# A change to a kernel

A Trainium2 kernel in raw Bass. Each change is traced through the code before it is run; then its result is given, and at the end why.

## The inputs

From the reference program:

~~~python
kernel_name = 'mk_cond_resid_d4_seqx_r8_0f8b9c'
~~~

The reference program's inputs, by name, type and shape:

~~~text
x: float32 [8, 128, 512]
itok_B_0_23: int32 [8]
itok_B_0_15: int32 [8]
itok_B_3_7: int32 [8]
itok_Bx16_0_63: int32 [8, 16]
itok_B_207_1644: int32 [8]
L0_cond_W: float32 [512, 512]
L0_cond_b: float32 [512]
L0_cond_lora_As: float32 [32, 512, 16]
L0_cond_lora_Bs: float32 [32, 16, 512]
L1_cond_weight: float32 [16, 512, 512]
L2_cond_A: float32 [8, 512, 16]
L2_cond_B: float32 [8, 16, 512]
L3_cond_Wq: float32 [4096, 512]
L3_cond_Wk: float32 [1024, 512]
L3_cond_Wv: float32 [1024, 512]
L3_cond_Wo: float32 [512, 4096]
L3_cond_q_norm_w: float32 [128]
L3_cond_k_norm_w: float32 [128]
L3_cond_k_cache: float32 [64, 32, 8, 128]
L3_cond_v_cache: float32 [64, 32, 8, 128]
~~~

## The kernel

This version passes the check below. Parts that the changes do not touch are left out, as marked.

~~~python
from contextlib import ExitStack
import numpy as np
import concourse.bass as bass
from concourse import mybir
ALU = mybir.AluOpType
ACT = mybir.ActivationFunctionType
F32 = mybir.dt.float32
F32R = mybir.dt.float32r
I32 = mybir.dt.int32
P = 128
B = 8
HID = 512
KT = HID // P
RANK = 16
SLOTS0, SLOTS1, SLOTS2 = 32, 16, 8
HQ, HK, D = 32, 8, 128
GROUP = HQ // HK
PAGES, PSIZE, NPP = 64, 32, 16
CACHE = NPP * PSIZE
CCH = CACHE // P
CH = CCH + 1
KEYS = CACHE + P
ROWS_PER_PAGE = PSIZE // CCH
UNITS = HK * B
WQKV = GROUP * D + 2 * D
WCOLS = KT * WQKV + GROUP * HID
WCH = WCOLS // B
AHEAD = B + 1
BLOCK = 32
NB = P // BLOCK
THETA = 10000.0
EPS = 1e-06
SCALE = 1.0 / float(np.sqrt(D))
LORA_SCALE = 2.0
NEG = -1e30
TWO_PI = 2.0 * np.pi
TURN_A = 6.28125
TURN_B = float(np.float32(np.round((TWO_PI - TURN_A) * 2.0**21) / 2.0**21))
TURN_C = float(TWO_PI - TURN_A - TURN_B)
ROUND_MAGIC = 1.5 * 2.0**23
PI_BELOW = float(np.nextafter(np.float32(np.pi), np.float32(0.0)))
def build(nc, x, x_t, ids0, ids1, ids2, table, lens, w0_t, bias0, lora_a, lora_b, w1_t, w2_b, w2_a,
          w_qkvo, q_norm, k_norm, k_rows, v_rows, inv_freq, row_in_table, ident_in, out):
    ctx = ExitStack()
    with ctx:
        def sem(name):
            return ctx.enter_context(nc.semaphore(name))
        def sb(name, shape, dt=F32, scope=ctx):
            return scope.enter_context(nc.sbuf_tensor(name, shape, dt))
        def pb(name, shape, scope=ctx):
            return scope.enter_context(nc.psum_tensor(name, shape, F32))
        w_hi = sb("w_hi", [P, 2, WCOLS], F32R)
        w_lo = sb("w_lo", [P, 2, WCOLS], F32R)
        w_raw = sb("w_raw", [P, 2, WCH])
# ... lines 55 to 59 left out
        ident = sb("ident", [P, P])
# ... lines 61 to 65 left out
        k_raw = sb("k_raw", [P, CCH * D])
# ... lines 67 to 69 left out
        xt_dram = nc.dram_tensor("xt_split", [B, P, 2, HID], F32).ap()
        w_raw_in = sem("w_raw_in")
        w_split = sem("w_split")
        w_rounded = sem("w_rounded")
# ... lines 74 to 76 left out
        def w_home(chunk):
            return ((chunk >> 3) & 1) * WCOLS + (chunk & 7) * WCH
        w_hi_flat = w_hi[:, :, :].rearrange("p s c -> p (s c)")
        w_lo_flat = w_lo[:, :, :].rearrange("p s c -> p (s c)")
        def weight_high(copy, chunk, raw):
            return copy(w_hi_flat[:, bass.ds(w_home(chunk), WCH)], raw)
        def weight_low(chunk, raw):
            hi = w_hi_flat[:, bass.ds(w_home(chunk), WCH)]
            lo = w_lo_flat[:, bass.ds(w_home(chunk), WCH)]
            return nc.gpsimd.tensor_tensor(lo, raw, hi.bitcast(F32), ALU.subtract)
        with ExitStack() as p1:
            def slot(s):
                return s % 2
# ... lines 90 to 136 left out
            def psem(name):
                return ctx.enter_context(nc.semaphore(name))
# ... lines 139 to 153 left out
            def one(t, at):
                return t[bass.ds(at, 1)].rearrange("a p k r -> p (a k) r") if len(t.shape) == 4 else t[bass.ds(at, 1)].rearrange("a p c -> (a p) c")
        with ExitStack() as p2:
            rot_a = sb("rot_a", [P, GROUP + 1, D], scope=p2)
            rot_b = sb("rot_b", [P, GROUP + 1, D], scope=p2)
            rot = sb("rot", [P, GROUP + 1, D], scope=p2)
            key_sum = sb("key_sum", [P, D], scope=p2)
# ... lines 161 to 165 left out
            kt_hi = sb("kt_hi", [P, 2 * KEYS], F32R, scope=p2)
            kt_lo = sb("kt_lo", [P, 2 * KEYS], F32R, scope=p2)
# ... lines 168 to 170 left out
            v_new = sb("v_new", [P, D], scope=p2)
            prob = sb("prob", [P, GROUP, KEYS], scope=p2)
            blocks = sb("blocks", [P, NB, CH, GROUP, BLOCK], scope=p2)
            prob_t = sb("prob_t", [P, NB, CH, GROUP, BLOCK], scope=p2)
            ot_hi = sb("ot_hi", [P, GROUP * P], F32R, scope=p2)
            ot_lo = sb("ot_lo", [P, GROUP * P], F32R, scope=p2)
            mask = sb("mask", [P, KEYS], scope=p2)
            low = sb("low", [P, GROUP], scope=p2)
            total = sb("total", [P, GROUP], scope=p2)
            inv = sb("inv", [P, GROUP], scope=p2)
# ... lines 181 to 187 left out
            def psem(name):
                return ctx.enter_context(nc.semaphore(name))
# ... lines 190 to 199 left out
            blocks_turned = psem("blocks_turned")
            pt_in = [psem(f"pt_in_{j}") for j in range(NB)]
            pv_done, ot_hi_out, ot_lo_out = psem("pv_done"), psem("ot_hi_out"), psem("ot_lo_out")
            out_proj, y_added, out_in = psem("out_proj"), psem("y_added"), psem("out_in")
            MIDDLE = KEYS - (512 - P)
            CUTS = ((KEYS - MIDDLE, KEYS), (0, KEYS - MIDDLE)), ((0, MIDDLE), (MIDDLE, KEYS))
            def keys_of(kt, u, lo, hi):
                return kt[:, bass.ds((u & 1) * KEYS + lo, hi - lo)]
            PAIR = 2 * P
            def next_value(u):
                return v_next[:, bass.ds((u & 1) * D, D)]
            def score_slot(h):
                return P + (h % 2) * KEYS
            with nc.Block() as block:
                @block.sync
                def _(sp):
# ... lines 216 to 273 left out
                    def next_input(u):
                        sp.wait_ge(kv_proj, u)
                        sp.nop(nofuse=True)
                        sp.dma_start(x_s[:, :, :].bitcast(F32), xt_dram[bass.ds(u & 7, 1), :, :, :].rearrange("a p s c -> p (a s) c")).then_inc(x_s_in, 16)
                    def place_blocks(n, first=False):
                        sp.wait_ge(blocks_turned, GROUP * (n + 1))
                        sp.nop(nofuse=True)
                        if not first:
                            sp.wait_ge(pv_done, 2 * n)
                        sp.nop(nofuse=True)
                        for a in range(NB):
                            for j in range(NB):
                                sp.dma_start(prob_t[j * BLOCK:(j + 1) * BLOCK, a, :, :, :].rearrange("p c h q -> p (c h q)"),
                                             blocks[a * BLOCK:(a + 1) * BLOCK, j, :, :, :].rearrange("p c h q -> p (c h q)")).then_inc(pt_in[j], 16)
                    def store_out(u):
                        sp.wait_ge(y_added, u + 1)
                        sp.nop(nofuse=True)
                        sp.dma_start(out[bass.ds(u & 7, 1), :, :].rearrange("a p c -> p (a c)"),
                                     y[:, bass.ds(u & 7, 1), :].rearrange("p a c -> p (a c)")).then_inc(out_in, 16)
                    def step(n, inputs, weights, finished, first=False):
                        if inputs:
                            next_input(n + 2)
                        if weights:
                            sp.wait_ge(w_split, n + AHEAD)
                            sp.nop(nofuse=True)
                            sp.dma_start(w_raw[:, 0, :], w_qkvo[bass.ds(n + AHEAD, 1), :, :].rearrange("a p c -> p (a c)")).then_inc(w_raw_in, 16)
                        place_blocks(n, first)
                        if finished:
                            store_out(n - 2)
                    sp.wait_ge(xt_stored, 32)
                    next_input(1)
                    sp.wait_ge(xt_stored, 16 * B)
                    step(0, True, True, False, first=True)
                    with sp.Fori(1, UNITS - AHEAD) as n:
                        step(n, True, True, False)
                    with sp.Fori(UNITS - AHEAD, UNITS - B + 2) as n:
                        step(n, True, False, False)
                    with sp.Fori(UNITS - B + 2, UNITS - 2) as n:
                        step(n, True, False, True)
# ... lines 313 to 318 left out
                def _(pool):
                    steps = [0]
                    def step(ins):
                        steps[0] += 1
                        ins.then_inc(pool_step, 1)
                        pool.wait_ge(pool_step, steps[0])
# ... lines 325 to 391 left out
                    def next_keys(u):
                        pool.wait_ge(kc_turned, u)
                        gather(u, k_row, k_row_set, k_raw, k_rows, k_in)
                    def next_values(u):
                        pool.wait_ge(pv_done, 2 * u)
                        gather(u, v_row, v_row_set, v_raw, v_rows, v_in)
                    def sum_queries(u, first=False):
                        pool.wait_ge(q_rotated, u + 1)
                        if not first:
                            pool.wait_ge(rot_turned, u)
                        nc.gpsimd.tensor_tensor(rot[:, 0:GROUP, :], rot_a[:, 0:GROUP, :], rot_b[:, 0:GROUP, :], ALU.add).then_inc(q_summed, 1)
                    def norm_factors(u):
                        pool.wait_ge(var_done, u + 1)
                        nc.gpsimd.tensor_tensor(rstd[:, :], var[:, :], neg_half[:, :], ALU.pow).then_inc(rstd_done, 1)
                    def move_new_value(u, values):
                        pool.wait_ge(vn_out, u + 1)
                        if values:
                            pool.wait_ge(pv_done, 2 * u)
                        pool.nop(nofuse=True)
                        nc.gpsimd.tensor_copy(v_new[:, :], next_value(u)).then_inc(vn_moved, 1)
                    def step(n, weights, keys, values, last):
                        if weights:
                            pool.wait_ge(w_rounded, n + AHEAD + 1)
                            weight_low(n + AHEAD, w_raw[:, 0, :]).then_inc(w_split, 1)
                        if not last:
                            sum_queries(n + 1)
                            norm_factors(n + 1)
                        if keys:
                            next_keys(n + 2)
                        move_new_value(n, values)
                        if values:
                            next_values(n)
                    sum_queries(0, first=True)
                    norm_factors(0)
                    next_keys(1)
                    step(0, True, True, False, False)
                    with pool.Fori(1, UNITS - AHEAD) as n:
                        step(n, True, True, True, False)
                    with pool.Fori(UNITS - AHEAD, UNITS - 2) as n:
                        step(n, False, True, True, False)
                    step(UNITS - 2, False, False, True, False)
                    step(UNITS - 1, False, False, True, True)
                @block.scalar
                def _(act):
                    def copy(dst, src):
                        return nc.scalar.activation(dst, src, ACT.Copy)
# ... lines 438 to 453 left out
                    def second_turned(e, first=False):
                        act.wait_ge(t2_done, e + 1)
                        if not first:
                            act.wait_ge(h2_done, e)
                        copy(x2t[:, :], ps_t2[:, :]).then_inc(t2_out, 1)
# ... lines 459 to 463 left out
                    def third_turned(e, first=False):
                        act.wait_ge(t3_done, e + 1)
                        if not first:
                            act.wait_ge(xt_stored, 16 * e)
                        copy(x3t[:, 0, :], ps_t3[:, :]).then_inc(t3_hi, 1)
                    def store(e):
                        act.wait_ge(t3_lo, e + 1)
                        act.dma_start(one(xt_dram, e), x3t[:, :, :].bitcast(F32)).then_inc(xt_stored, 16)
# ... lines 472 to 504 left out
                    def copy(dst, src):
                        return nc.scalar.activation(dst, src, ACT.Copy)
                    def square(src, h):
                        nc.scalar.activation(junk[:, h, :], src, ACT.Square, accum_out=sq[:, h:h + 1]).then_inc(sq_done, 1)
                    def query_squares(u, heads, first=False):
                        act.wait_ge(q_rotated, u + 1)
                        if not first:
                            act.wait_ge(var_done, u)
                        for h in heads:
                            square(ps_q[:, h * D:(h + 1) * D], h)
                    def key_squares(u):
                        act.wait_ge(kv_proj, u + 1)
                        square(ps_kv[:, 0:D], GROUP)
                    def scale_key(u):
                        act.wait_ge(key_summed, u + 1)
                        act.wait_ge(rstd_done, u + 1)
                        nc.scalar.activation(rot[:, GROUP, :], key_sum[:, :], ACT.Copy, scale=rstd[:, GROUP:GROUP + 1]).then_inc(key_scaled, 1)
                    def cached_high(u, first=False):
                        act.wait_ge(kc_turned, u + 1)
                        if not first:
                            act.wait_ge(scores, GROUP * (u - 1))
                        copy(keys_of(kt_hi, u, 0, CACHE), ps_x[:, :]).then_inc(kc_hi_out, 1)
                    def rotated_high(u):
                        act.wait_ge(rot_turned, u + 1)
                        copy(qt_hi[:, :], ps_q[:, :])
                        copy(keys_of(kt_hi, u, CACHE, KEYS), ps_kv[:, 2 * D:3 * D]).then_inc(qt_hi_out, 1)
                    def out_high(u, pair, first=False):
                        act.wait_ge(pv_done, 2 * u + pair + 1)
                        if not first:
                            act.wait_ge(out_proj, u)
                        copy(ot_hi[:, pair * PAIR:(pair + 1) * PAIR], ps_o[pair][:, 0:PAIR]).then_inc(ot_hi_out, 1)
                    def new_value(u, first=False):
                        if not first:
                            act.wait_ge(vn_moved, u - 1)
                        copy(next_value(u), ps_kv[:, D:2 * D]).then_inc(vn_out, 1)
                    def exps(n, h):
                        act.wait_ge(low_done, GROUP * n + h + 1)
                        nc.scalar.activation(prob[:, h, :], prob[:, h, :], ACT.Exp, bias=low[:, h:h + 1], scale=-1.0,
                                             accum_out=total[:, h:h + 1]).then_inc(exp_done, 1)
                    def normalize(n, h):
                        act.wait_ge(inv_done, GROUP * n + h + 1)
                        nc.scalar.activation(prob[:, h, :], prob[:, h, :], ACT.Copy, scale=inv[:, h:h + 1]).then_inc(prob_done, 1)
                    def step(n, last, first=False, second=False):
                        exps(n, 0)
                        exps(n, 1)
                        normalize(n, 0)
                        normalize(n, 1)
                        if not last:
                            query_squares(n + 1, range(GROUP))
                            key_squares(n + 1)
                            new_value(n + 1, first=first)
                            cached_high(n + 1, first=first)
                        exps(n, 2)
                        if not first:
                            out_high(n - 1, 0, first=second)
                        exps(n, 3)
                        if not last:
                            scale_key(n + 1)
                        normalize(n, 2)
                        if not first:
                            out_high(n - 1, 1, first=second)
                        if not last:
                            rotated_high(n + 1)
                        normalize(n, 3)
                    store(B - 2)
                    second_turned(B - 1)
                    query_squares(0, range(GROUP), first=True)
                    key_squares(0)
                    new_value(0, first=True)
                    second_low_rank(B - 1)
                    cached_high(0, first=True)
                    scale_key(0)
                    rotated_high(0)
                    third_turned(B - 1)
                    store(B - 1)
                    step(0, False, first=True)
                    step(1, False, second=True)
                    with act.Fori(2, UNITS - 1) as n:
                        step(n, False)
                    step(UNITS - 1, True)
                    out_high(UNITS - 1, 0)
                    out_high(UNITS - 1, 1)
                @block.tensor
                def _(pe):
                    def turn(dst, src, done):
                        for k in range(KT):
                            mm = nc.tensor.transpose(dst[:, k * P:(k + 1) * P], src[:, k * P:(k + 1) * P], ident[:, :])
                        mm.then_inc(done, 1)
# ... lines 593 to 631 left out
                    def layer_2_out(e, at):
                        pe.wait_ge(h2_out, e + 1)
                        nc.tensor.matmul(ps_l2[:, :], h2[:, :], a2[:, at, :], start=True, stop=True).then_inc(l2_done, 1)
# ... lines 635 to 672 left out
                    def weight_rows(unit, at, size):
                        home = ((unit >> 3) & 1) * WCOLS + at
                        return w_hi_flat[:, bass.ds(home, size)], w_lo_flat[:, bass.ds(home, size)]
# ... lines 676 to 682 left out
                    def project_queries(u, first=False):
                        pe.wait_ge(x_s_in, 16 * (u + 1))
                        if not first:
                            pe.wait_ge(w_split, ((u >> 3) << 3) + B)
                            pe.wait_ge(qt_lo_out, u)
                        project(ps_q[:, :], u, 0, GROUP * D).then_inc(q_proj, 1)
                    def project_new_key(u, first=False):
                        if not first:
                            pe.wait_ge(vn_out, u)
                        project(ps_kv[:, 0:2 * D], u, GROUP * D, 2 * D).then_inc(kv_proj, 1)
                    def turn_cached(u, added=None):
                        if added is not None:
                            pe.wait_ge(y_added, added)
                        pe.wait_ge(k_in, 16 * (u + 1))
                        for c in range(CCH):
                            mm = nc.tensor.transpose(ps_x[:, c * P:(c + 1) * P], k_raw[:, c * D:(c + 1) * D], ident[:, :])
                        mm.then_inc(kc_turned, 1)
                    def turn_rotated(u):
                        pe.wait_ge(q_summed, u + 1)
                        pe.wait_ge(key_scaled, u + 1)
                        for h in range(GROUP):
                            nc.tensor.transpose(ps_q[:, h * P:(h + 1) * P], rot[:, h, :], ident[:, :])
                        nc.tensor.transpose(ps_kv[:, 2 * D:3 * D], rot[:, GROUP, :], ident[:, :]).then_inc(rot_turned, 1)
                    def score_pair(n, pair):
                        pe.wait_ge(low_done, GROUP * n + 2 * pair)
                        heads = 2 * pair, 2 * pair + 1
                        def part(h, piece):
                            lo, hi = CUTS[h % 2][piece]
                            q = qt_hi[:, h * P:(h + 1) * P], qt_lo[:, h * P:(h + 1) * P]
                            return three(ps_s[:, score_slot(h) + lo:score_slot(h) + hi], q,
                                         (keys_of(kt_hi, n, lo, hi), keys_of(kt_lo, n, lo, hi)), True, True)
                        for h in heads:
                            part(h, 0)
                        for h in heads:
                            part(h, 1).then_inc(scores, 1)
                    def values(u, first=False):
                        pe.wait_ge(v_in, 16 * (u + 1))
                        pe.wait_ge(vn_moved, u + 1)
                        for j in range(NB):
                            pe.wait_ge(pt_in[j], 16 * NB * (u + 1))
                        if not first:
                            pe.wait_ge(ot_lo_out, 2 * u)
                        for pair in (0, 1):
                            for c in range(CH):
                                v = v_raw[:, c * D:(c + 1) * D] if c < CCH else v_new[:, :]
                                mm = nc.tensor.matmul(ps_o[pair][:, 0:PAIR], v,
                                                      prob_t[:, :, c, 2 * pair:2 * pair + 2, :].rearrange("p a h q -> p h a q"),
                                                      start=c == 0, stop=c == CH - 1)
                            mm.then_inc(pv_done, 1)
                    def put_out(u):
                        for h in range(GROUP):
                            if h % 2 == 0:
                                pe.wait_ge(ot_lo_out, 2 * u + h // 2 + 1)
                            ot = ot_hi[:, h * P:(h + 1) * P], ot_lo[:, h * P:(h + 1) * P]
                            mm = three(ps_x[:, :], ot, weight_rows(u, KT * WQKV + h * HID, HID), h == 0, h == GROUP - 1)
                        mm.then_inc(out_proj, 1)
                    def step(n, last, first=False, second=False, wait_added=True):
                        pe.wait_ge(qt_lo_out, n + 1)
                        pe.wait_ge(kc_lo_out, n + 1)
                        score_pair(n, 0)
                        if not last:
                            project_queries(n + 1)
                            project_new_key(n + 1)
                            turn_cached(n + 1, n - 1 if wait_added else None)
                        score_pair(n, 1)
                        if not first:
                            values(n - 1, first=second)
                        if not last:
                            turn_rotated(n + 1)
                        if not first:
                            pe.wait_ge(kc_lo_out, n + 1 if last else n + 2)
                            put_out(n - 1)
                    pe.wait_ge(w_split, B)
                    project_queries(0, first=True)
                    project_new_key(0, first=True)
                    pe.wait_ge(x2_out, B)
                    turn(ps_t2, x2[:, slot(B - 1), :], t2_done)
                    turn_cached(0)
                    layer_2_in(B // 2 - 1, 1)
                    layer_2_out(B - 1, slot(B - 1))
                    turn_rotated(0)
                    pe.wait_ge(x3_out, B)
                    pe.wait_ge(t3_lo, B - 1)
                    turn(ps_t3, x3, t3_done)
                    step(0, False, first=True, wait_added=False)
                    step(1, False, second=True, wait_added=False)
                    with pe.Fori(2, UNITS - 1) as n:
                        step(n, False)
                    step(UNITS - 1, True)
                    values(UNITS - 1)
                    put_out(UNITS - 1)
                @block.vector
                def _(dve):
                    def rest(dst, src, high):
                        return nc.vector.tensor_tensor(dst, src, high.bitcast(F32), ALU.subtract)
# ... lines 778 to 780 left out
                    def third_turned(e):
                        dve.wait_ge(t3_hi, e + 1)
                        rest(x3t[:, 1, :], ps_t3[:, :], x3t[:, 0, :]).then_inc(t3_lo, 1)
# ... lines 784 to 795 left out
                    def keep_sum(e):
                        dve.wait_ge(x3_out, e + 1)
                        nc.vector.tensor_copy(y[:, bass.ds(e, 1), :].rearrange("p a c -> p (a c)"), x3[:, :]).then_inc(y_out, 1)
# ... lines 799 to 844 left out
                    def rest(dst, src, high):
                        return nc.vector.tensor_tensor(dst, src, high.bitcast(F32), ALU.subtract)
                    def set_mask(u):
                        nc.vector.tensor_scalar(mask[:, 0:CACHE], pos[:, :], len_f[:, bass.ds(u & 7, 1)], NEG,
                                                ALU.is_ge, ALU.mult).then_inc(mask_set, 1)
# ... lines 850 to 881 left out
                    def gains(u, first=False):
                        dve.wait_ge(rstd_done, u + 1)
                        nc.vector.tensor_scalar(q_gain[:, :], rstd[:, 0:GROUP], -SCALE, None, ALU.mult).then_inc(gain_done, 1)
                    def weights_high(n):
                        dve.wait_ge(w_raw_in, 16 * (n + 1))
                        weight_high(nc.vector.tensor_copy, n + AHEAD, w_raw[:, 0, :]).then_inc(w_rounded, 1)
                    def cached_low(u):
                        dve.wait_ge(kc_hi_out, u + 1)
                        rest(keys_of(kt_lo, u, 0, CACHE), ps_x[:, :], keys_of(kt_hi, u, 0, CACHE)).then_inc(kc_lo_out, 1)
                    def rotated_low(u):
                        dve.wait_ge(qt_hi_out, u + 1)
                        rest(qt_lo[:, :], ps_q[:, :], qt_hi[:, :])
                        rest(keys_of(kt_lo, u, CACHE, KEYS), ps_kv[:, 2 * D:3 * D], keys_of(kt_hi, u, CACHE, KEYS)).then_inc(qt_lo_out, 1)
                    def out_low(u, pair):
                        dve.wait_ge(ot_hi_out, 2 * u + pair + 1)
                        half = slice(pair * PAIR, (pair + 1) * PAIR)
                        rest(ot_lo[:, half], ps_o[pair][:, 0:PAIR], ot_hi[:, half]).then_inc(ot_lo_out, 1)
                    def lowest(n, h):
                        dve.wait_ge(scores, GROUP * n + h + 1)
                        dve.nop(nofuse=True)
                        nc.vector.tensor_tensor_reduce(
                            out=prob[:, h, :], in0=ps_s[:, score_slot(h):score_slot(h) + KEYS], in1=mask[:, :], scale=q_gain[:, h:h + 1], scalar=3.0e38,
                            op0=ALU.add, op1=ALU.min, accum_out=low[:, h:h + 1]).then_inc(low_done, 1)
                    def inverse(n, h):
                        dve.wait_ge(exp_done, GROUP * n + h + 1)
                        nc.vector.reciprocal(inv[:, h:h + 1], total[:, h:h + 1]).then_inc(inv_done, 1)
                    def add_out(u):
                        dve.wait_ge(out_proj, u + 1)
                        yb = y[:, bass.ds(u & 7, 1), :].rearrange("p a c -> p (a c)")
                        nc.vector.tensor_tensor(yb, ps_x[:, :], yb, ALU.add).then_inc(y_added, 1)
                    def turn_blocks(n, h, first=False):
                        dve.wait_ge(prob_done, GROUP * n + h + 1)
                        if h == 0 and not first:
                            for j in range(NB):
                                dve.wait_ge(pt_in[j], 16 * NB * n)
                        nc.vector.transpose(blocks[:, :, :, h, :].rearrange("p j c q -> p c j q"),
                                            prob[:, h, :].rearrange("p (c j k) -> p c j k", c=CH, j=NB)).then_inc(blocks_turned, 1)
                    def step(n, weights, last, add=True, first=False):
                        if add:
                            add_out(n - 2)
                        if weights:
                            weights_high(n)
                        dve.wait_ge(mask_set, n + 1)
                        dve.wait_ge(gain_done, n + 1)
                        if not first:
                            dve.wait_ge(blocks_turned, GROUP * n)
                        lowest(n, 0)
                        lowest(n, 1)
                        inverse(n, 0)
                        inverse(n, 1)
                        if not last:
                            rotate_queries(n + 1)
                            rotate_queries_rest(n + 1)
                        turn_blocks(n, 0, first)
                        turn_blocks(n, 1)
                        if not last:
                            variances(n + 1)
                            rotate_key(n + 1)
                        lowest(n, 2)
                        lowest(n, 3)
                        if not last:
                            cached_low(n + 1)
                        if not first:
                            out_low(n - 1, 0)
                        inverse(n, 2)
                        inverse(n, 3)
                        if not first:
                            out_low(n - 1, 1)
                        turn_blocks(n, 2)
                        if not last:
                            rotated_low(n + 1)
                            gains(n + 1)
                        turn_blocks(n, 3)
                        if not last:
                            dve.wait_ge(low_done, GROUP * (n + 1))
                            set_mask(n + 1)
                    dve.wait_ge(tables_set, 1)
# ... lines 959 to 964 left out
                    dve.wait_ge(x2_out, B)
                    third_sum(B - 1, slot(B - 1))
                    gains(0)
                    cached_low(0)
                    rotated_low(0)
                    keep_sum(B - 1)
                    third_turned(B - 1)
                    dve.wait_ge(y_out, B)
                    nc.vector.memset(mask[:, CACHE:], 0.0)
                    set_mask(0)
                    step(0, True, False, add=False, first=True)
                    step(1, True, False, add=False)
                    with dve.Fori(2, UNITS - AHEAD) as n:
                        step(n, True, False)
                    with dve.Fori(UNITS - AHEAD, UNITS - 1) as n:
                        step(n, False, False)
                    step(UNITS - 1, False, True)
                    add_out(UNITS - 2)
                    out_low(UNITS - 1, 0)
                    out_low(UNITS - 1, 1)
                    add_out(UNITS - 1)
def kernel(x, itok_B_0_23, itok_B_0_15, itok_B_3_7, itok_Bx16_0_63, itok_B_207_1644, L0_cond_W, L0_cond_b,
# ... lines 987 to 994 left out
    def swap(a):
        return np.swapaxes(np.asarray(a), -1, -2)
# ... lines 997 to 1001 left out
    w_qkvo = np.concatenate([qkv, wo], axis=2).reshape(HK, P, B, WCH).transpose(0, 2, 1, 3).reshape(UNITS, P, WCH)
# ... lines 1003 to 1035 left out
    for name, a in arrays.items():
        a = np.ascontiguousarray(a)
        sent[f"{name}_dram"] = a
        args.append(nc.dram_tensor(f"{name}_dram", a.shape, mybir.dt.from_np(a.dtype), kind="ExternalInput").ap())
    args.append(nc.dram_tensor("out_dram", (B, P, HID), F32, kind="ExternalOutput").ap())
# ... lines 1041 to 1044 left out
~~~

## The check

Each version is built for the chip and then run in the instruction-level simulator with its race detector on. The run must end, and the outputs must be finite and agree with the reference within bounds. A version can fail by a data race, a semaphore race, a deadlock, NaN or inf, wrong values, a read of memory that it has not written, or a refusal by the build. The simulator fills memory that was never written with NaN and refuses most reads of bytes that still belong to an earlier tile. The race detector takes semaphore waits and drains, with what follows from them, as order. Queue order serves between TensorE's matmuls and transposes, except in the row-tile case below; on another engine it does not order a compute instruction's write after an earlier compute instruction's read, whatever the distance. It also counts as data races, when nothing orders them, two engines on one PSUM bank and 32-partition quadrant, reads included; two matmuls from different row tiles of one tiling mode into one bank and quadrant; and two Pool instructions in which different Q7 cores both read or both write the same 16 partitions, the cores being counted from each operand's start partition. A wait on an engine's compute instruction covers its earlier compute instructions. Most reads of SBUF or PSUM bytes last written under another tensor's name are refused, padding included.

## Change 1, to the kernel above

~~~diff
--- before.py
+++ after.py
@@ -78,6 +78,8 @@
             return ((chunk >> 3) & 1) * WCOLS + (chunk & 7) * WCH
         w_hi_flat = w_hi[:, :, :].rearrange("p s c -> p (s c)")
         w_lo_flat = w_lo[:, :, :].rearrange("p s c -> p (s c)")
+        def raw_weights(chunk):
+            return w_raw[:, bass.ds(chunk & 1, 1), :].rearrange("p a c -> p (a c)")
         def weight_high(copy, chunk, raw):
             return copy(w_hi_flat[:, bass.ds(w_home(chunk), WCH)], raw)
         def weight_low(chunk, raw):
@@ -154,6 +156,7 @@
             def one(t, at):
                 return t[bass.ds(at, 1)].rearrange("a p k r -> p (a k) r") if len(t.shape) == 4 else t[bass.ds(at, 1)].rearrange("a p c -> (a p) c")
         with ExitStack() as p2:
+            mask = sb("mask", [P, KEYS], scope=p2)
             rot_a = sb("rot_a", [P, GROUP + 1, D], scope=p2)
             rot_b = sb("rot_b", [P, GROUP + 1, D], scope=p2)
             rot = sb("rot", [P, GROUP + 1, D], scope=p2)
@@ -171,10 +174,9 @@
             v_new = sb("v_new", [P, D], scope=p2)
             prob = sb("prob", [P, GROUP, KEYS], scope=p2)
             blocks = sb("blocks", [P, NB, CH, GROUP, BLOCK], scope=p2)
-            prob_t = sb("prob_t", [P, NB, CH, GROUP, BLOCK], scope=p2)
+            prob_t = sb("prob_t", [P, 2 * NB * CH * GROUP * BLOCK], scope=p2)
             ot_hi = sb("ot_hi", [P, GROUP * P], F32R, scope=p2)
             ot_lo = sb("ot_lo", [P, GROUP * P], F32R, scope=p2)
-            mask = sb("mask", [P, KEYS], scope=p2)
             low = sb("low", [P, GROUP], scope=p2)
             total = sb("total", [P, GROUP], scope=p2)
             inv = sb("inv", [P, GROUP], scope=p2)
@@ -206,6 +208,13 @@
             def keys_of(kt, u, lo, hi):
                 return kt[:, bass.ds((u & 1) * KEYS + lo, hi - lo)]
             PAIR = 2 * P
+            RUN = CH * GROUP * BLOCK
+            def place_block(issuer, n, a, j):
+                issuer.dma_start(prob_t[j * BLOCK:(j + 1) * BLOCK, bass.ds((n & 1) * NB * RUN + a * RUN, RUN)],
+                                 blocks[a * BLOCK:(a + 1) * BLOCK, j, :, :, :].rearrange("p c h q -> p (c h q)")).then_inc(pt_in[j], 16)
+            def turned_probs(u, c, pair):
+                half = prob_t[:, bass.ds((u & 1) * NB * RUN, NB * RUN)]
+                return half.rearrange("p (a c h q) -> p h a c q", a=NB, c=CH, h=GROUP)[:, 2 * pair:2 * pair + 2, :, c, :]
             def next_value(u):
                 return v_next[:, bass.ds((u & 1) * D, D)]
             def score_slot(h):
@@ -275,16 +284,20 @@
                         sp.wait_ge(kv_proj, u)
                         sp.nop(nofuse=True)
                         sp.dma_start(x_s[:, :, :].bitcast(F32), xt_dram[bass.ds(u & 7, 1), :, :, :].rearrange("a p s c -> p (a s) c")).then_inc(x_s_in, 16)
+                    def next_weights(n):
+                        sp.wait_ge(w_split, n + AHEAD - 1)
+                        sp.nop(nofuse=True)
+                        sp.dma_start(w_raw[:, bass.ds((n + AHEAD) & 1, 1), :].rearrange("p a c -> p (a c)"),
+                                     w_qkvo[bass.ds(n + AHEAD, 1), :, :].rearrange("a p c -> p (a c)")).then_inc(w_raw_in, 16)
                     def place_blocks(n, first=False):
                         sp.wait_ge(blocks_turned, GROUP * (n + 1))
                         sp.nop(nofuse=True)
                         if not first:
-                            sp.wait_ge(pv_done, 2 * n)
-                        sp.nop(nofuse=True)
-                        for a in range(NB):
+                            sp.wait_ge(pv_done, 2 * (n - 1))
+                            sp.nop(nofuse=True)
+                        for a in range(NB - 1):
                             for j in range(NB):
-                                sp.dma_start(prob_t[j * BLOCK:(j + 1) * BLOCK, a, :, :, :].rearrange("p c h q -> p (c h q)"),
-                                             blocks[a * BLOCK:(a + 1) * BLOCK, j, :, :, :].rearrange("p c h q -> p (c h q)")).then_inc(pt_in[j], 16)
+                                place_block(sp, n, a, j)
                     def store_out(u):
                         sp.wait_ge(y_added, u + 1)
                         sp.nop(nofuse=True)
@@ -294,19 +307,19 @@
                         if inputs:
                             next_input(n + 2)
                         if weights:
-                            sp.wait_ge(w_split, n + AHEAD)
-                            sp.nop(nofuse=True)
-                            sp.dma_start(w_raw[:, 0, :], w_qkvo[bass.ds(n + AHEAD, 1), :, :].rearrange("a p c -> p (a c)")).then_inc(w_raw_in, 16)
+                            next_weights(n + 1)
                         place_blocks(n, first)
                         if finished:
                             store_out(n - 2)
                     sp.wait_ge(xt_stored, 32)
                     next_input(1)
+                    next_weights(0)
                     sp.wait_ge(xt_stored, 16 * B)
                     step(0, True, True, False, first=True)
-                    with sp.Fori(1, UNITS - AHEAD) as n:
+                    step(1, True, True, False, first=True)
+                    with sp.Fori(2, UNITS - AHEAD - 1) as n:
                         step(n, True, True, False)
-                    with sp.Fori(UNITS - AHEAD, UNITS - B + 2) as n:
+                    with sp.Fori(UNITS - AHEAD - 1, UNITS - B + 2) as n:
                         step(n, True, False, False)
                     with sp.Fori(UNITS - B + 2, UNITS - 2) as n:
                         step(n, True, False, True)
@@ -409,28 +422,32 @@
                             pool.wait_ge(pv_done, 2 * u)
                         pool.nop(nofuse=True)
                         nc.gpsimd.tensor_copy(v_new[:, :], next_value(u)).then_inc(vn_moved, 1)
-                    def step(n, weights, keys, values, last):
+                    def step(n, weights, keys, last, first=False, second=False):
+                        if not first:
+                            move_new_value(n - 1, not second)
+                            if not second:
+                                next_values(n - 1)
                         if weights:
                             pool.wait_ge(w_rounded, n + AHEAD + 1)
-                            weight_low(n + AHEAD, w_raw[:, 0, :]).then_inc(w_split, 1)
+                            weight_low(n + AHEAD, raw_weights(n + AHEAD)).then_inc(w_split, 1)
                         if not last:
                             sum_queries(n + 1)
                             norm_factors(n + 1)
                         if keys:
                             next_keys(n + 2)
-                        move_new_value(n, values)
-                        if values:
-                            next_values(n)
                     sum_queries(0, first=True)
                     norm_factors(0)
                     next_keys(1)
-                    step(0, True, True, False, False)
-                    with pool.Fori(1, UNITS - AHEAD) as n:
-                        step(n, True, True, True, False)
+                    step(0, True, True, False, first=True)
+                    step(1, True, True, False, second=True)
+                    with pool.Fori(2, UNITS - AHEAD) as n:
+                        step(n, True, True, False)
                     with pool.Fori(UNITS - AHEAD, UNITS - 2) as n:
-                        step(n, False, True, True, False)
-                    step(UNITS - 2, False, False, True, False)
-                    step(UNITS - 1, False, False, True, True)
+                        step(n, False, True, False)
+                    step(UNITS - 2, False, False, False)
+                    step(UNITS - 1, False, False, True)
+                    move_new_value(UNITS - 1, True)
+                    next_values(UNITS - 1)
                 @block.scalar
                 def _(act):
                     def copy(dst, src):
@@ -519,11 +536,11 @@
                         act.wait_ge(key_summed, u + 1)
                         act.wait_ge(rstd_done, u + 1)
                         nc.scalar.activation(rot[:, GROUP, :], key_sum[:, :], ACT.Copy, scale=rstd[:, GROUP:GROUP + 1]).then_inc(key_scaled, 1)
-                    def cached_high(u, first=False):
+                    def cached_high(u, bank, first=False):
                         act.wait_ge(kc_turned, u + 1)
                         if not first:
                             act.wait_ge(scores, GROUP * (u - 1))
-                        copy(keys_of(kt_hi, u, 0, CACHE), ps_x[:, :]).then_inc(kc_hi_out, 1)
+                        copy(keys_of(kt_hi, u, 0, CACHE), bank[:, :]).then_inc(kc_hi_out, 1)
                     def rotated_high(u):
                         act.wait_ge(rot_turned, u + 1)
                         copy(qt_hi[:, :], ps_q[:, :])
@@ -544,7 +561,15 @@
                     def normalize(n, h):
                         act.wait_ge(inv_done, GROUP * n + h + 1)
                         nc.scalar.activation(prob[:, h, :], prob[:, h, :], ACT.Copy, scale=inv[:, h:h + 1]).then_inc(prob_done, 1)
-                    def step(n, last, first=False, second=False):
+                    def place_blocks(n, first=False):
+                        act.wait_ge(blocks_turned, GROUP * (n + 1))
+                        if not first:
+                            act.wait_ge(pv_done, 2 * (n - 1))
+                        for j in range(NB):
+                            place_block(act, n, NB - 1, j)
+                    def step(n, last, head=True, out=True, first=False):
+                        if head:
+                            out_high(n - 2, 1, first=first)
                         exps(n, 0)
                         exps(n, 1)
                         normalize(n, 0)
@@ -552,36 +577,37 @@
                         if not last:
                             query_squares(n + 1, range(GROUP))
                             key_squares(n + 1)
-                            new_value(n + 1, first=first)
-                            cached_high(n + 1, first=first)
+                            new_value(n + 1, first=not out)
                         exps(n, 2)
-                        if not first:
-                            out_high(n - 1, 0, first=second)
                         exps(n, 3)
+                        normalize(n, 2)
                         if not last:
                             scale_key(n + 1)
-                        normalize(n, 2)
-                        if not first:
-                            out_high(n - 1, 1, first=second)
+                            cached_high(n + 1, ps_o1, first=not out)
+                        normalize(n, 3)
                         if not last:
                             rotated_high(n + 1)
-                        normalize(n, 3)
+                        if out:
+                            out_high(n - 1, 0, first=not head)
+                        place_blocks(n, first=not head)
                     store(B - 2)
                     second_turned(B - 1)
                     query_squares(0, range(GROUP), first=True)
                     key_squares(0)
                     new_value(0, first=True)
                     second_low_rank(B - 1)
-                    cached_high(0, first=True)
+                    cached_high(0, ps_x, first=True)
                     scale_key(0)
                     rotated_high(0)
                     third_turned(B - 1)
                     store(B - 1)
-                    step(0, False, first=True)
-                    step(1, False, second=True)
-                    with act.Fori(2, UNITS - 1) as n:
+                    step(0, False, head=False, out=False)
+                    step(1, False, head=False)
+                    step(2, False, first=True)
+                    with act.Fori(3, UNITS - 1) as n:
                         step(n, False)
                     step(UNITS - 1, True)
+                    out_high(UNITS - 2, 1)
                     out_high(UNITS - 1, 0)
                     out_high(UNITS - 1, 1)
                 @block.tensor
@@ -690,12 +716,12 @@
                         if not first:
                             pe.wait_ge(vn_out, u)
                         project(ps_kv[:, 0:2 * D], u, GROUP * D, 2 * D).then_inc(kv_proj, 1)
-                    def turn_cached(u, added=None):
-                        if added is not None:
-                            pe.wait_ge(y_added, added)
+                    def turn_cached(u, bank, evicted=None):
+                        if evicted is not None:
+                            pe.wait_ge(ot_lo_out, evicted)
                         pe.wait_ge(k_in, 16 * (u + 1))
                         for c in range(CCH):
-                            mm = nc.tensor.transpose(ps_x[:, c * P:(c + 1) * P], k_raw[:, c * D:(c + 1) * D], ident[:, :])
+                            mm = nc.tensor.transpose(bank[:, c * P:(c + 1) * P], k_raw[:, c * D:(c + 1) * D], ident[:, :])
                         mm.then_inc(kc_turned, 1)
                     def turn_rotated(u):
                         pe.wait_ge(q_summed, u + 1)
@@ -715,7 +741,7 @@
                             part(h, 0)
                         for h in heads:
                             part(h, 1).then_inc(scores, 1)
-                    def values(u, first=False):
+                    def values(u, cached, first=False):
                         pe.wait_ge(v_in, 16 * (u + 1))
                         pe.wait_ge(vn_moved, u + 1)
                         for j in range(NB):
@@ -723,53 +749,57 @@
                         if not first:
                             pe.wait_ge(ot_lo_out, 2 * u)
                         for pair in (0, 1):
+                            if pair == 1:
+                                pe.wait_ge(kc_lo_out, cached)
                             for c in range(CH):
                                 v = v_raw[:, c * D:(c + 1) * D] if c < CCH else v_new[:, :]
-                                mm = nc.tensor.matmul(ps_o[pair][:, 0:PAIR], v,
-                                                      prob_t[:, :, c, 2 * pair:2 * pair + 2, :].rearrange("p a h q -> p h a q"),
+                                mm = nc.tensor.matmul(ps_o[pair][:, 0:PAIR], v, turned_probs(u, c, pair),
                                                       start=c == 0, stop=c == CH - 1)
                             mm.then_inc(pv_done, 1)
-                    def put_out(u):
+                    def put_out(u, first=False):
+                        if not first:
+                            pe.wait_ge(y_added, u)
+                        pe.wait_ge(ot_lo_out, 2 * u + 2)
                         for h in range(GROUP):
-                            if h % 2 == 0:
-                                pe.wait_ge(ot_lo_out, 2 * u + h // 2 + 1)
                             ot = ot_hi[:, h * P:(h + 1) * P], ot_lo[:, h * P:(h + 1) * P]
                             mm = three(ps_x[:, :], ot, weight_rows(u, KT * WQKV + h * HID, HID), h == 0, h == GROUP - 1)
                         mm.then_inc(out_proj, 1)
-                    def step(n, last, first=False, second=False, wait_added=True):
+                    def step(n, last, out=True, pv=True, first=False):
                         pe.wait_ge(qt_lo_out, n + 1)
                         pe.wait_ge(kc_lo_out, n + 1)
                         score_pair(n, 0)
                         if not last:
                             project_queries(n + 1)
+                        score_pair(n, 1)
+                        if not last:
                             project_new_key(n + 1)
-                            turn_cached(n + 1, n - 1 if wait_added else None)
-                        score_pair(n, 1)
-                        if not first:
-                            values(n - 1, first=second)
+                            turn_cached(n + 1, ps_o1, 2 * (n - 1) if out else None)
+                        if out:
+                            put_out(n - 2, first=first)
                         if not last:
                             turn_rotated(n + 1)
-                        if not first:
-                            pe.wait_ge(kc_lo_out, n + 1 if last else n + 2)
-                            put_out(n - 1)
+                        if pv:
+                            values(n - 1, n + 1 if last else n + 2, first=not out)
                     pe.wait_ge(w_split, B)
                     project_queries(0, first=True)
                     project_new_key(0, first=True)
                     pe.wait_ge(x2_out, B)
                     turn(ps_t2, x2[:, slot(B - 1), :], t2_done)
-                    turn_cached(0)
+                    turn_cached(0, ps_x)
                     layer_2_in(B // 2 - 1, 1)
                     layer_2_out(B - 1, slot(B - 1))
                     turn_rotated(0)
                     pe.wait_ge(x3_out, B)
                     pe.wait_ge(t3_lo, B - 1)
                     turn(ps_t3, x3, t3_done)
-                    step(0, False, first=True, wait_added=False)
-                    step(1, False, second=True, wait_added=False)
-                    with pe.Fori(2, UNITS - 1) as n:
+                    step(0, False, out=False, pv=False)
+                    step(1, False, out=False)
+                    step(2, False, first=True)
+                    with pe.Fori(3, UNITS - 1) as n:
                         step(n, False)
                     step(UNITS - 1, True)
-                    values(UNITS - 1)
+                    put_out(UNITS - 2)
+                    values(UNITS - 1, UNITS)
                     put_out(UNITS - 1)
                 @block.vector
                 def _(dve):
@@ -884,10 +914,10 @@
                         nc.vector.tensor_scalar(q_gain[:, :], rstd[:, 0:GROUP], -SCALE, None, ALU.mult).then_inc(gain_done, 1)
                     def weights_high(n):
                         dve.wait_ge(w_raw_in, 16 * (n + 1))
-                        weight_high(nc.vector.tensor_copy, n + AHEAD, w_raw[:, 0, :]).then_inc(w_rounded, 1)
-                    def cached_low(u):
+                        weight_high(nc.vector.tensor_copy, n + AHEAD, raw_weights(n + AHEAD)).then_inc(w_rounded, 1)
+                    def cached_low(u, bank):
                         dve.wait_ge(kc_hi_out, u + 1)
-                        rest(keys_of(kt_lo, u, 0, CACHE), ps_x[:, :], keys_of(kt_hi, u, 0, CACHE)).then_inc(kc_lo_out, 1)
+                        rest(keys_of(kt_lo, u, 0, CACHE), bank[:, :], keys_of(kt_hi, u, 0, CACHE)).then_inc(kc_lo_out, 1)
                     def rotated_low(u):
                         dve.wait_ge(qt_hi_out, u + 1)
                         rest(qt_lo[:, :], ps_q[:, :], qt_hi[:, :])
@@ -916,42 +946,42 @@
                                 dve.wait_ge(pt_in[j], 16 * NB * n)
                         nc.vector.transpose(blocks[:, :, :, h, :].rearrange("p j c q -> p c j q"),
                                             prob[:, h, :].rearrange("p (c j k) -> p c j k", c=CH, j=NB)).then_inc(blocks_turned, 1)
-                    def step(n, weights, last, add=True, first=False):
-                        if add:
-                            add_out(n - 2)
-                        if weights:
-                            weights_high(n)
+                    def step(n, weights, last, head=True, out=True, first=False):
+                        if head:
+                            out_low(n - 2, 1)
                         dve.wait_ge(mask_set, n + 1)
                         dve.wait_ge(gain_done, n + 1)
                         if not first:
                             dve.wait_ge(blocks_turned, GROUP * n)
                         lowest(n, 0)
                         lowest(n, 1)
+                        if weights:
+                            weights_high(n)
                         inverse(n, 0)
                         inverse(n, 1)
                         if not last:
                             rotate_queries(n + 1)
                             rotate_queries_rest(n + 1)
+                        lowest(n, 2)
+                        lowest(n, 3)
                         turn_blocks(n, 0, first)
-                        turn_blocks(n, 1)
                         if not last:
                             variances(n + 1)
                             rotate_key(n + 1)
-                        lowest(n, 2)
-                        lowest(n, 3)
-                        if not last:
-                            cached_low(n + 1)
-                        if not first:
-                            out_low(n - 1, 0)
+                        turn_blocks(n, 1)
                         inverse(n, 2)
                         inverse(n, 3)
-                        if not first:
-                            out_low(n - 1, 1)
+                        if head:
+                            add_out(n - 2)
                         turn_blocks(n, 2)
                         if not last:
                             rotated_low(n + 1)
                             gains(n + 1)
                         turn_blocks(n, 3)
+                        if not last:
+                            cached_low(n + 1, ps_o1)
+                        if out:
+                            out_low(n - 1, 0)
                         if not last:
                             dve.wait_ge(low_done, GROUP * (n + 1))
                             set_mask(n + 1)
@@ -965,20 +995,21 @@
                     dve.wait_ge(x2_out, B)
                     third_sum(B - 1, slot(B - 1))
                     gains(0)
-                    cached_low(0)
+                    cached_low(0, ps_x)
                     rotated_low(0)
                     keep_sum(B - 1)
                     third_turned(B - 1)
                     dve.wait_ge(y_out, B)
                     nc.vector.memset(mask[:, CACHE:], 0.0)
                     set_mask(0)
-                    step(0, True, False, add=False, first=True)
-                    step(1, True, False, add=False)
+                    step(0, True, False, head=False, out=False, first=True)
+                    step(1, True, False, head=False)
                     with dve.Fori(2, UNITS - AHEAD) as n:
                         step(n, True, False)
                     with dve.Fori(UNITS - AHEAD, UNITS - 1) as n:
                         step(n, False, False)
                     step(UNITS - 1, False, True)
+                    out_low(UNITS - 2, 1)
                     add_out(UNITS - 2)
                     out_low(UNITS - 1, 0)
                     out_low(UNITS - 1, 1)
~~~

### Trace

1. Hunks in order.
 - `raw_weights(chunk)` selects half `chunk & 1` of `w_raw`.
 - `mask` is allocated earlier in `p2`, and `prob_t` becomes two halves of NB*RUN = 2560 floats.
 - `place_block` and `turned_probs` index those halves.
 - SP: `next_weights` waits on `w_split` one lower and runs one chunk earlier. `place_blocks` issues a = 0..2 and waits `pv_done` 2(n-1).
 - Pool: `move_new_value` and `next_values` move to the head of the next step.
 - Act: `cached_high` takes a bank, `out_high(n-2, 1)` moves to the head, and the a = 3 blocks are placed here.
 - PE: cached keys turn into `ps_o1`, `put_out` lags by two units, and `values` waits `kc_lo_out` before pair 1.
 - DVE: `weights_high`, `add_out`, `out_low` and `cached_low` are reordered.

2. Space and names. `prob_t` grows by 10240 bytes per partition, and the total cannot be formed because allocations are left out. The line that creates `ps_o1` is not printed (only `ps_o[pair]` is), so nothing is guessed about its name or width.

3. Layout of `prob_t`. A run is 5*4*32 = 640 floats in order c, h, q. Block (n, a, j) goes to (n&1)*2560 + a*640 on partitions 32j..32j+31. `turned_probs` splits the half as (a c h q), then takes c and two heads, giving p, h, a, q with steps 32, 640, 1. The order matches the old read.

4. Reuse of a `prob_t` half. Is slot n&1 free? `place_blocks(n)` waits `pv_done >= 2*(n-1)`, which is the end of `values(n-2)`, the last reader. For n = 0 and 1 both issuers pass `first`, and those halves are fresh. At n = 2 the wait is 2, after `values(0)`. Act carries the same wait.

5. `pt_in[j]` from two queues. Each unit adds 4*16 = 64, three quarters from SP and one from Act. `values(u)` waits 64(u+1). The blocks of n+1 need `blocks_turned` 4(n+2), and `turn_blocks(n+1, 0)` first waits `16 * NB * (n+1)`, the full count for unit n. Unit n+1's increments therefore cannot stand in for unit n's. The same wait protects `blocks` from being overwritten while it is being read.

6. The `ps_o1` bank. In PE step n, `turn_cached(n+1)` waits `ot_lo_out >= 2*(n-1)`. The last of those increments is `out_low(n-2, 1)`, which follows `out_high(n-2, 1)`, so both evictions are over. `values(n-1)` pair 1 waits `kc_lo_out >= n+2`, so `cached_high(n+1)` and `cached_low(n+1)` have finished. In steps 0 and 1 there is no eviction wait; step 1 overwrites what step 0 turned only after `kc_lo_out >= 2` at its head. At n = 63 no keys are turned and the argument is n+1 = 64, the last value reached. The bank stays ordered.

7. `ps_x` and `ot`. `put_out(u)` waits `y_added >= u` and `ot_lo_out >= 2u+2`. At u = 0 the earlier user is `turn_cached(0)`, evicted before `kc_lo_out` 1. `out_high(n-1, 0)` waits `out_proj >= n-1`, after `put_out(n-2)`, so neither half of `ot_hi` changes under a reader.

8. Is there a cycle? In step n, DVE's `turn_blocks(n, 3)` needs `normalize(n, 3)`, preceded on Act by `cached_high(n+1)`, which needs `turn_cached(n+1)`, which needs `out_low(n-2, 1)` at DVE's head. That needs `values(n-2)`, at the end of PE step n-1. `add_out(n-2)` needs `put_out(n-2)`, before `turn_rotated(n+1)`. DVE's `out_low(n-1, 0)` needs Act's `out_high(n-1, 0)`, then `pv_done` 2n-1, which needs the blocks of n-1. These were released in step n-1. No loop appears.

9. The new value path. `move_new_value(n-1)` waits `vn_out` n and `pv_done` 2(n-1). `new_value(n+1)` waits `vn_moved` n before writing the same `v_next` half. The last trips, `move_new_value(63)` and `next_values(63)`, stand after the loop, before PE's `values(63)` can start.

10. Weight homes. `weights_high(n)` writes chunk n+9. At n = 7 that is chunk 16, over columns 0..639 of the set used by units 0..7. Unit 7's projections ran in PE step 6. The output weights start at column 3072, in chunk 4 of a set, overwritten at n = 11; `put_out(7)` is in step 9, and DVE has passed `add_out(8)` in step 10. The later `put_out` is covered.

11. `w_raw` bytes. `next_weights(n)` loads chunk n+9 into half (n+9)&1 after `w_split >= n+8`, meaning chunk n+7, the last tenant of that half, has been rounded and subtracted. At n = 0, chunk 9 goes to half 1 once chunks 0..7 are split. `split_chunk` is left out, so which half chunk 8 used is not visible. In the steady state the overwrite is ordered.

12. `w_raw_in` counts. How many loads can be in flight? Before the change, SP waited `w_split >= n + AHEAD` before chunk n+9; that covers the split of chunk n+8, whose own load had therefore landed. Only one load was ever outstanding. Now `next_weights(0)` issues chunk 9. In `step(0)`, `next_weights(1)` waits `w_split >= 9`, satisfied by chunk 8's split, and issues chunk 10 with `.then_inc(w_raw_in, 16)`. Nothing in that wait shows that chunk 9 has landed.

13. Can another wait close it? `next_input(2)` stands before it and waits `kv_proj >= 2`, from `project_new_key(1)` in PE step 0. That follows `score_pair(0, 1)`, which waits `low_done >= 2`, from `lowest(0, 1)`. On DVE, `weights_high(0)`, the instruction that waits for chunk 9, comes after `lowest(0, 1)`. `project_queries(1)` waits only `w_split >= 8`. The SP `wait_ge(xt_stored, 16 * B)` concerns the stores of x. No path leads through the landing of chunk 9.

14. Consequence. `weights_high(0)` waits `w_raw_in >= 16`. With chunks 9 and 10 outstanding, increments from both add into that count, so 16 can be reached by some of each. The Trainium skill page "DMA: Bandwidth & Descriptors" states that two DMAs in flight on one semaphore let the earlier wait pass before its data has landed, and that completion is not FIFO per issuing engine. Sharing the SP queue thus does not order these two loads' increments.

15. Middle trip. At n = 30, chunk 39 was issued in SP step 29. Step 30 issues chunk 40 after `kv_proj >= 32` and `w_split >= 39`, the latter being the split of chunk 38. DVE's `weights_high(30)` waits 16*31 and may still be pending, behind `lowest(30, 1)`. The overlap recurs on every trip. The last load is chunk 63, issued at step 53, with chunk 62 possibly still outstanding.

16. Weighing. Halves, banks, `ot` and the block counts are ordered by printed lines. The fault is that one counter serves two outstanding weight loads, so `dve.wait_ge(w_raw_in, 16 * (n + 1))` can be met by different increments. The early read of `w_raw` would follow from that, but the ambiguous wait comes first. The forecast is a semaphore race on `w_raw_in`, first possible at n = 0.

Verdict before the run: it fails with a semaphore race (chance of passing: 17 in 100).

### Result

The version failed with a semaphore race.

~~~text
SemaphoreRace: SP (I-443) increments semaphore 100:w_raw_in from 16 to 32 and is not ordered after DVE (I-3070)'s wait for it >= 16, which can be met by SP (I-436) (incremented it to 16) and also by this update: on hardware the wait may pass after either.
~~~

## Trying a fix

Steps 12 to 14 found it: I-436 is the load of `next_weights(0)`, I-443 that of `next_weights(1)`, and I-3070 waits for 16. One repair puts load 1's increment after load 0's; SP waiting `16 * n` supplies this, keeping both halves and the early issue.

~~~diff
--- before.py
+++ after.py
@@ -286,4 +286,6 @@
                         sp.dma_start(x_s[:, :, :].bitcast(F32), xt_dram[bass.ds(u & 7, 1), :, :, :].rearrange("a p s c -> p (a s) c")).then_inc(x_s_in, 16)
                     def next_weights(n):
+                        sp.wait_ge(w_raw_in, 16 * n)
+                        sp.nop(nofuse=True)
                         sp.wait_ge(w_split, n + AHEAD - 1)
                         sp.nop(nofuse=True)
~~~

Load n adds to `w_raw_in` only after all 16 * n increments of the earlier loads, so DVE's wait for `16 * (n + 1)` has one meaning. At n = 0 the wait is for 0. The new wait needs only a landing, never DVE's progress, so no cycle arises. The remaining risk is a hidden fault in left-out lines: the half used by chunk 8, or bytes and banks that the moved `mask` and `ps_o1` share with the first phase. Chance of passing: 77 in 100.

The patched version passed the check.

The run confirms that the added wait removes the semaphore race and that nothing else fails the check; the patched version was not run on a chip. The patch cures the fault and keeps both halves of `w_raw`. It gives up having two weight loads in flight. One semaphore per half would keep that overlap.

## Why change 1 failed

The race report names an increment that is not ordered after the wait. The full rule is that a wait must not be meetable by another increment that is ordered neither after the wait nor after the increments it counts. Before the change, `sp.wait_ge(w_split, n + AHEAD)` put each load after the split of the previous chunk, hence after the DVE's wait. The patch uses the second order instead. A chip could round weights that have not landed (not run).

The trace in hindsight. The forecast before the run was right. Step 12 decided it, with step 13 excluding the `kv_proj` route and step 14 the landing order. One slip, in step 13: "`project_queries(1)` waits only `w_split >= 8`". It also waits `x_s_in` >= 32 and `qt_lo_out` >= 1; neither waits for chunk 9's load, so the finding stands. Step 11 left chunk 8's half open because `split_chunk` is left out, and step 2 did not form the space total. The patched version keeps the doubled `prob_t`, both halves of `w_raw`, the bank moves and the lagged `put_out`, which settles for the check that steps 2 to 11 hide no failure there.

To carry over. When a load is moved one trip earlier into a second buffer half, check that the issuing wait still follows either the consumer's wait on the completion semaphore or the increments which that wait counts. Freeing the half does not separate two loads counted on one semaphore.
